# A change to a kernel

A Trainium2 kernel in Tile for eight cores. Each change is traced through the code before it is run; then its result is given, and at the end why.

## The inputs

From the reference program:

~~~python
kernel_name = 'mk_early_fusion_d1_tok_img768_r4_15b259'
~~~

The reference program's inputs, by name, type and shape, before any split over the cores:

~~~text
x: bfloat16 [32, 224, 224, 3]
txt: bfloat16 [32, 77, 192]
L0_tok_W: bfloat16 [192, 768]
L0_tok_b: bfloat16 [192]
L0_tok_cls_token: bfloat16 [1, 1, 192]
L0_tok_pos_embed: bfloat16 [1, 197, 192]
L0_attn_Wq: bfloat16 [192, 192]
L0_attn_bq: bfloat16 [192]
L0_attn_Wk: bfloat16 [192, 192]
L0_attn_bk: bfloat16 [192]
L0_attn_Wv: bfloat16 [192, 192]
L0_attn_bv: bfloat16 [192]
L0_attn_Wo: bfloat16 [192, 192]
L0_attn_bo: bfloat16 [192]
L0_ffn_Wsc: bfloat16 [192, 4]
L0_ffn_bsc: bfloat16 [4]
L0_ffn_W1c: bfloat16 [4, 192, 768]
L0_ffn_b1c: bfloat16 [4, 768]
L0_ffn_W2c: bfloat16 [4, 768, 192]
L0_ffn_b2c: bfloat16 [4, 192]
L0_ffn_Wsu: bfloat16 [192, 4]
L0_ffn_bsu: bfloat16 [4]
L0_ffn_W1u: bfloat16 [4, 192, 768]
L0_ffn_b1u: bfloat16 [4, 768]
L0_ffn_W2u: bfloat16 [4, 768, 192]
L0_ffn_b2u: bfloat16 [4, 192]
~~~

## The kernel

This version passes the check below.

~~~python
import numpy as np
import ml_dtypes
import concourse.bass as bass
from concourse import mybir
F32 = mybir.dt.float32
BF = mybir.dt.bfloat16
U16 = mybir.dt.uint16
I32 = mybir.dt.int32
ALU = mybir.AluOpType
ACTF = mybir.ActivationFunctionType
AX = mybir.AxisListType
NB = 4
S = 274
NT = NB * S
TT = 9
TW = TT * 128
D = 192
F = 768
CAP = 2192
NS = 1536
def input_shard_spec():
    return {
        "x": (("core_a", "core_b", "hbm"), None, None, None),
        "txt": (("core_a", "core_b", "hbm"), None, None),
    }
def _tables():
    bf = ml_dtypes.bfloat16
    r = np.arange(128)
    h4, half, j = r // 32, (r % 32) // 16, r % 16
    cs = np.zeros((128, 3, S), np.float32)
    s = np.arange(S, dtype=np.float32)
    for g in range(3):
        d = 64 * g + 16 * h4 + j
        inv = (1.0 / (np.float32(10000.0) ** ((d // 2).astype(np.float32) * 2.0 / D))).astype(np.float32)
        ang = s[None, :] * inv[:, None]
        sgn = np.where(d % 2 == 0, -1.0, 1.0)[:, None]
        cs[:, g, :] = np.where(half[:, None] == 0, np.cos(ang), sgn * np.sin(ang))
    ident = np.eye(128, dtype=np.float32)
    dup = ((r[:, None] // 32 == r[None, :] // 32) & (r[:, None] % 16 == r[None, :] % 16)).astype(np.float32)
    ind = np.zeros((2, TW), np.float32)
    for b in range(NB):
        ind[1, S * b] = 1.0
        ind[0, S * b + 1 : S * b + 197] = 1.0
    valid = np.zeros((128, TT), np.float32)
    tt = np.arange(TT)[None, :]
    valid[:] = ((tt // 3) * 384 + 3 * r[:, None] + tt % 3 < NT).astype(np.float32)
    tb = np.zeros((128, 264), np.float32)
    tb[:, 0:128] = r[:, None] < r[None, :]
    tb[:, 128:256] = r[:, None] % 16 == r[None, :] % 16
    tb[:, 256:264] = r[:, None] // 16 == np.arange(8)[None, :]
    tf = np.zeros((128, 192), np.float32)
    tf[:, 0:96] = 16 * np.arange(96)
    tf[:, 96:112] = np.arange(16) - 7.5
    tf[:, 112:121] = 128 * np.arange(9) - 2
    tf[:, 121:133] = np.arange(12)
    tf[:, 133] = r
    tf[:, 134] = r - 64
    tf[:, 136:154] = np.repeat(128 * (np.arange(9) - 9), 2)
    tf[:, 154:163] = (1 - valid) * 1536 - 7.5
    tf[:, 163:172] = valid
    return (
        cs.astype(bf),
        np.concatenate([ident, dup], 1).astype(bf),
        ind.astype(bf),
        tb.astype(bf),
        tf,
    )
def kernel(tc, ins, outs):
    nc = tc.nc
    out = outs[0]
    I = {k: v[tuple(slice(None) for _ in v.shape)] for k, v in ins.items()}
    cs_np, id_np, ind_np, tb_np, tf_np = _tables()
    cs_d = nc.inline_tensor(cs_np, name="cs_tab")
    id_d = nc.inline_tensor(id_np, name="id_tab")
    ind_d = nc.inline_tensor(ind_np, name="ind_tab")
    tb_d = nc.inline_tensor(tb_np, name="tb_tab")
    tf_d = nc.inline_tensor(tf_np, name="tf_tab")
    with tc.sbuf_pool(name="const", bufs=1) as cp, tc.sbuf_pool(name="work", bufs=3) as wp, tc.psum_pool(
        name="ps", bufs=1
    ) as pp:
        def cols(t):
            return slice(384 * (t // 3) + t % 3, 384 * (t // 3) + 384, 3)
        rot = [["m1"], 0]
        def m1(shape, dt=F32):
            rot[1] += 1
            tag = rot[0][rot[1] % len(rot[0])]
            return pp.tile(shape, dt, tag=tag, bufs=2 if tag == "m1" else 1, name="m1")
        WIDE, NARROW = ["m1", "O", "m1", "L"], ["m1"]
        def s2(shape, dt=F32):
            return pp.tile(shape, dt, tag="s2", bufs=2, name="s2")
        def ol(nm):
            return pp.tile([128, S], F32, tag=nm, bufs=1, name=nm)
        xr = cp.tile([112, 8, 672], BF, name="xr", tag="tB", bufs=1)
        xv = I["x"].rearrange("b (h e i) w c -> (b h e) i (w c)", e=2, i=8)
        idd = cp.tile([128, 256], BF, name="idd")
        ident, dup = idd[:, 0:128], idd[:, 128:256]
        wt = cp.tile([128, 2, F], BF, name="wt")
        wqk = cp.tile([128, 2, 2, D], BF, name="wqk")
        wv = cp.tile([128, 2, D], BF, name="wv")
        cs = cp.tile([128, 3, S], BF, name="cs")
        hb = nc.dram_tensor("hb_scratch", [NT, D], BF)
        hbv = hb[:, :].rearrange("(b s) d -> b s d", b=NB)
        add = cp.tile([128, TT, D], BF, name="add", tag="tG", bufs=1)
        ind = cp.tile([128, TW], BF, name="ind", tag="tH", bufs=1)
        bc = cp.tile([128, D], BF, name="bc")
        wos = cp.tile([128, 3, D], BF, name="wos")
        for q in range(2):
            nc.sync.dma_start(out=xr[:, :, 336 * q : 336 * q + 336], in_=xv[:, :, 336 * q : 336 * q + 336])
        nc.scalar.dma_start(out=idd[:], in_=id_d[:, :])
        nc.scalar.dma_start(out=wt[:, 0, :], in_=I["L0_tok_W"][0:128, :])
        nc.scalar.dma_start(out=wt[0:64, 1, :], in_=I["L0_tok_W"][128:192, :])
        for qk, nm in enumerate("qk"):
            w = I["L0_attn_W" + nm]
            nc.scalar.dma_start(out=wqk[:, 0, qk, :], in_=w[0:128, :])
            nc.sync.dma_start(out=wqk[0:64, 1, qk, :], in_=w[128:192, :])
            nc.sync.dma_start(
                out=wqk[64:65, 1, qk, :], in_=I["L0_attn_b" + nm].rearrange("(o d) -> o d", o=1)
            )
        dm = cp.tile([128, 8], F32, name="dm")
        nc.vector.memset(dm[:], 0.0)
        nc.scalar.preload_act_table_set("natural_log_exp_and_others")
        nc.vector.memset(ind[:], 0.0)
        nc.vector.memset(bc[:], 0.0)
        nc.vector.memset(add[96:128, 6:9, :], 0.0)
        nc.sync.dma_start(out=ind[0:2, :], in_=ind_d[:, :])
        nc.sync.dma_start(out=bc[0:1, :], in_=I["L0_tok_b"].rearrange("(o d) -> o d", o=1))
        nc.sync.dma_start(out=bc[1:2, :], in_=I["L0_tok_cls_token"][0, :, :])
        nc.scalar.dma_start(out=wv[:, 0, :], in_=I["L0_attn_Wv"][0:128, :])
        nc.sync.dma_start(out=wv[0:64, 1, :], in_=I["L0_attn_Wv"][128:192, :])
        nc.sync.dma_start(out=wv[64:65, 1, :], in_=I["L0_attn_bv"].rearrange("(o d) -> o d", o=1))
        nc.sync.dma_start(out=cs[:], in_=cs_d[:, :, :])
        XT = cp.tile([128, 6, TW], BF, name="XT", tag="tA", bufs=1)
        nc.gpsimd.memset(XT[:, :, NT:TW], 0.0)
        XTb = XT[:, :, 0:NT].rearrange("p s (b f) -> p s b f", b=NB)
        nc.gpsimd.memset(XTb[:, :, :, 197:S], 0.0)
        nc.gpsimd.memset(XTb[:, :, :, 0:1], 0.0)
        mhalf = cp.tile([128, 1], F32, name="mhalf")
        nc.gpsimd.memset(mhalf[:], -0.5)
        rk = cp.tile([128, 3, NB, 384], BF, name="rk", tag="tE", bufs=1)
        vt = cp.tile([128, NB, 3, 208], BF, name="vt", tag="tD", bufs=1)
        nc.vector.memset(vt[:, :, 2, :], 0.0)
        nc.vector.memset(vt[:, :, :, 192:208], 1.0)
        on32 = cp.tile([128, 32], BF, name="on32")
        nc.vector.memset(on32[:], 1.0)
        aT = cp.tile([128, 3, TW], BF, name="aT")
        nc.vector.memset(aT[:, :, NT:TW], 0.0)
        nc.vector.memset(wos[:], 0.0)
        for h4 in range(4):
            nc.sync.dma_start(
                out=wos[32 * h4 : 32 * h4 + 16, :, :],
                in_=I["L0_attn_Wo"].rearrange("(g h j) d -> h j g d", g=3, h=4)[h4],
            )
        nc.sync.dma_start(out=wos[112:113, 2, :], in_=I["L0_attn_bo"].rearrange("(o d) -> o d", o=1))
        NR = 3
        nrs = []
        for i in range(NR):
            n_ = cp.tile([128, 256], BF, name=f"nr{i}")
            nc.vector.memset(n_[:, 192:256], 0.0)
            nc.vector.memset(n_[:, 192:193], 1.0)
            nrs.append(n_)
        wz = cp.tile([128, 512], BF, name="wz")
        nc.vector.memset(wz[:], 0.0)
        rot[0] = WIDE
        for i in range(12):
            wps = m1([128, 512])
            nc.tensor.matmul(wps[:], lhsT=wz[:, 0:128], rhs=wz[:], start=True, stop=True)
        xq = cp.tile([112, 14, 3, 8, 16], BF, name="xq", tag="tC", bufs=1)
        xrv = xr[:].rearrange("p i (w t u) -> p t w i u", t=3, u=16)
        for hf in range(2):
            for th in range(3):
                (nc.gpsimd if th == 2 else nc.vector).tensor_copy(
                    out=xq[:, 7 * hf : 7 * hf + 7, th], in_=xrv[:, th, 7 * hf : 7 * hf + 7]
                )
        nc.gpsimd.dma_start(out=hbv[:, 0:197, :], in_=I["L0_tok_pos_embed"][0:1, :, :].broadcast_to([NB, 197, D]))
        nc.gpsimd.dma_start(out=hbv[:, 197:S, :], in_=I["txt"])
        nc.gpsimd.memset(rk[:, :, :, S:384], 0.0)
        nc.sync.dma_start(
            out=add[:, 0:6, :].rearrange("p (c i) d -> p c (i d)", c=2),
            in_=hb[0:768, :].rearrange("(c p i) d -> p c (i d)", c=2, i=3),
        )
        nc.sync.dma_start(
            out=add[0:109, 6:9, :].rearrange("p i d -> p (i d)"),
            in_=hb[768:1095, :].rearrange("(p i) d -> p (i d)", i=3),
        )
        nc.sync.dma_start(out=add[109:110, 6, :], in_=hb[1095:1096, :])
        wtp = cp.tile([128, 2, 16, 48], BF, name="wtp")
        wtq = cp.tile([128, 2, 3, 16, 16], BF, name="wtq")
        for k, P in ((0, 128), (1, 64)):
            for c in range(3):
                nc.vector.tensor_copy(
                    out=wtp[0:P, k].rearrange("p i (j c) -> p i j c", c=3)[:, :, :, c],
                    in_=wt[0:P, k, 256 * c : 256 * c + 256].rearrange("p (i j) -> p i j", i=16),
                )
            nc.scalar.copy(out=wtq[0:P, k], in_=wtp[0:P, k].rearrange("p i (t u) -> p t i u", t=3))
        ws = cp.tile([128, 6, D], BF, name="ws")
        for th in range(3):
            ps = m1([128, 2, D], BF)
            for e in range(2):
                for k, P in ((0, 128), (1, 64)):
                    nc.tensor.transpose(
                        ps[:, e, 128 * k : 128 * k + P],
                        wtq[0:P, k, th, 8 * e : 8 * e + 8, :].rearrange("p i u -> p (i u)"),
                        ident[0:P, 0:P],
                    )
            nc.scalar.copy(out=ws[:, 2 * th : 2 * th + 2, :], in_=ps[:])
        for hf in range(2):
            for th in range(3):
                ps = s2([128, 7, 112], BF)
                for w in range(7):
                    nc.tensor.transpose(
                        ps[:, w, :], xq[:, 7 * hf + w, th].rearrange("p i u -> p (i u)"), ident[0:112, 0:112]
                    )
                pv = ps[:].rearrange("p w (b h e) -> p e b h w", b=NB, e=2)
                for e in range(2):
                    dst = (
                        XT[:, 2 * th + e, 0:NT]
                        .rearrange("p (b f) -> p b f", b=NB)[:, :, 1:197]
                        .rearrange("p b (h w) -> p b h w", w=14)[:, :, :, 7 * hf : 7 * hf + 7]
                    )
                    if e:
                        nc.scalar.copy(out=dst, in_=pv[:, e])
                    else:
                        nc.vector.tensor_copy(out=dst, in_=pv[:, e])
        sqk = cp.tile([128, 2, 2, 12, 2, 16], BF, name="sqk")
        for kk, P in ((0, 128), (1, 65)):
            sv = wqk[0:P, kk].rearrange("p q (h j) -> p q h j", j=16)
            nc.vector.tensor_copy(out=sqk[0:P, kk, :, :, 0, :], in_=sv)
            for qk in range(2):
                sp_ = wqk[0:P, kk, qk].rearrange("p (h i two) -> p h i two", h=12, two=2)
                op_ = sqk[0:P, kk, qk, :, 1, :].rearrange("p h (i two) -> p h i two", two=2)
                nc.vector.tensor_copy(out=op_[:, :, :, 0], in_=sp_[:, :, :, 1])
                nc.vector.tensor_copy(out=op_[:, :, :, 1], in_=sp_[:, :, :, 0])
        h = cp.tile([128, TT, D], F32, name="h")
        hnT = cp.tile([128, 2, TW], BF, name="hnT")
        qf = cp.tile([128, 3, NT], BF, name="qf", tag="tF", bufs=1)
        lnc = [0]
        def stats(t):
            st_ = wp.tile([128, 6], F32, name="st")
            nc.vector.bn_stats(out=st_[:], in_=h[:, t, :])
            mv = wp.tile([128, 2], F32, name="mv", bufs=4)
            nc.vector.bn_aggr(out=mv[:], in_=st_[:])
            rs = wp.tile([128, 1], F32, name="rs", bufs=4)
            nc.gpsimd.tensor_scalar_add(rs[:], mv[:, 1:2], 1e-5)
            nc.gpsimd.tensor_tensor(out=rs[:], in0=rs[:], in1=mhalf[:], op=ALU.pow)
            return mv, rs
        def norm(t, mvrs, dst):
            mv, rs = mvrs
            nr = nrs[lnc[0] % NR]
            lnc[0] += 1
            nc.vector.tensor_scalar(
                out=nr[:, 0:D], in0=h[:, t, :], scalar1=mv[:, 0:1], scalar2=rs[:], op0=ALU.subtract, op1=ALU.mult
            )
            ps = m1([128, 2, 128], BF)
            nc.tensor.transpose(ps[:, 0, :], nr[:, 0:128], ident)
            nc.tensor.transpose(ps[:, 1, :], nr[:, 128:256], ident)
            nc.scalar.copy(out=dst, in_=ps[:])
        held = {}
        def frontA(t):
            z = m1([128, D])
            for s in range(6):
                nc.tensor.matmul(
                    z[:], lhsT=XT[:, s, cols(t)], rhs=ws[:, s, :], start=(s == 0), stop=False
                )
            nc.tensor.matmul(z[:], lhsT=ind[:, cols(t)], rhs=bc[:], start=False, stop=True)
            nc.vector.tensor_tensor(out=h[:, t, :], in0=z[:], in1=add[:, t, :], op=ALU.add)
            held[t] = stats(t)
        def frontB(t):
            norm(t, held.pop(t), hnT[:, :, cols(t)])
        def proj(b, g, qk):
            ps = m1([128, S])
            for kk, P in ((0, 128), (1, 65)):
                nc.tensor.matmul(
                    ps[:],
                    lhsT=sqk[0:P, kk, qk, 4 * g : 4 * g + 4].rearrange("p h f j -> p (h f j)"),
                    rhs=hnT[0:P, kk, S * b : S * b + S],
                    start=(kk == 0),
                    stop=(kk == 1),
                )
            return ps
        def qproj(b, g):
            ps = proj(b, g, 0)
            nc.vector.tensor_tensor(out=qf[:, g, S * b : S * b + S], in0=ps[:], in1=cs[:, g, :], op=ALU.mult)
        def kproj(b, g):
            ps = proj(b, g, 1)
            kf = wp.tile([128, S], BF, name="kf")
            nc.vector.tensor_tensor(out=kf[:], in0=ps[:], in1=cs[:, g, :], op=ALU.mult)
            held["k", b, g] = kf
        def kdup(b, g):
            ps2 = m1([128, S])
            nc.tensor.matmul(ps2[:], lhsT=dup, rhs=held.pop(("k", b, g))[:], start=True, stop=True)
            nc.scalar.copy(out=rk[:, g, b, 0:S], in_=ps2[:])
        def vproj(b, kt):
            m = min(128, S - 128 * kt)
            ps = m1([128, D])
            for kk, P in ((0, 128), (1, 65)):
                nc.tensor.matmul(
                    ps[0:m, :],
                    lhsT=hnT[0:P, kk, S * b + 128 * kt : S * b + 128 * kt + m],
                    rhs=wv[0:P, kk, :],
                    start=(kk == 0),
                    stop=(kk == 1),
                )
            nc.vector.tensor_copy(out=vt[0:m, b, kt, 0:192], in_=ps[0:m, :])
        OFF = (0, 274, 420)
        pts = {}
        OL = {}
        def score(b, g, hp):
            c0 = S * b
            sp = s2([128, 2, 512])
            for kt in range(3):
                for hh in range(2):
                    r0 = 32 * (2 * hp + hh)
                    n = S - 128 * kt
                    nc.tensor.matmul(
                        sp[:, hh, OFF[kt] : OFF[kt] + n],
                        lhsT=rk[r0 : r0 + 32, g, b, 128 * kt : 128 * kt + 128],
                        rhs=qf[r0 : r0 + 32, g, c0 + 128 * kt : c0 + S],
                        start=True,
                        stop=True,
                        skip_group_check=True,
                    )
            pt = wp.tile([128, 2, 548], BF, name="pt", bufs=4)
            nc.scalar.activation(out=pt[:, :, 0:438], in_=sp[:, :, 0:438], func=ACTF.Exp, scale=0.25)
            pm = pt[:].rearrange("p h (k c) -> p h k c", c=274)[:, :, :, 0:128]
            nc.gpsimd.affine_select(
                out=pm, in_=pm, pattern=[[0, 2], [0, 2], [1, 128]], compare_op=ALU.is_ge, fill=0.0, base=0,
                channel_multiplier=-1,
            )
            pm2 = pt[:, :, 420:438]
            nc.gpsimd.affine_select(
                out=pm2, in_=pm2, pattern=[[0, 2], [1, 18]], compare_op=ALU.is_ge, fill=0.0, base=0,
                channel_multiplier=-1,
            )
            pts[b, g, hp] = pt
        def av(b, g, hp):
            if hp == 0:
                OL[b, g] = (ol("O"), ol("L"))
            O, L = OL[b, g]
            pt = pts.pop((b, g, hp))
            for dst in (O, L):
                for kt in range(3):
                    for hh in range(2):
                        h4 = 2 * hp + hh
                        n = S - 128 * kt
                        c = 16 * (4 * g + h4)
                        nc.tensor.matmul(
                            dst[32 * h4 : 32 * h4 + 32, 128 * kt : S],
                            lhsT=vt[:, b, kt, c : c + 32] if dst is O else on32[:],
                            rhs=pt[:, hh, OFF[kt] : OFF[kt] + n],
                            start=(kt == 0),
                            stop=(kt == 2),
                            skip_group_check=True,
                        )
            if hp == 1:
                del OL[b, g]
                rl = wp.tile([128, S], F32, name="rl")
                nc.scalar.activation(out=rl[:], in_=L[:], func=ACTF.Ln)
                nc.scalar.activation(out=rl[:], in_=rl[:], func=ACTF.Exp, scale=-1.0)
                nc.vector.tensor_tensor(out=aT[:, g, S * b : S * b + S], in0=O[:], in1=rl[:], op=ALU.mult)
        w1a = cp.tile([128, 8, F], BF, name="w1a")
        w1b = cp.tile([65, 8, F], BF, name="w1b")
        w2 = cp.tile([128, 8, 6, D], BF, name="w2")
        b2 = cp.tile([128, 2, D], BF, name="b2")
        wr0 = cp.tile([128, 8], BF, name="wr0")
        wr1 = cp.tile([65, 8], BF, name="wr1")
        tf = cp.tile([128, 192], F32, name="tf")
        tb = cp.tile([128, 264], BF, name="tb")
        on128 = cp.tile([128, 128], BF, name="on128")
        gT = cp.tile([128, 2, TW + 8], BF, name="gT")
        st = cp.tile([128, 2, 4], F32, name="stt")
        lg = cp.tile([128, TT, 2, 4], F32, name="lg")
        tri, msel, m8 = tb[:, 0:128], tb[:, 128:256], tb[:, 256:264]
        hi96, lo16, k9, i12 = tf[:, 0:96], tf[:, 96:112], tf[:, 112:121], tf[:, 121:133]
        pcol, pm64, tcon, inval, valid = tf[:, 133:134], tf[:, 134:135], tf[:, 136:154], tf[:, 154:163], tf[:, 163:172]
        def load_ffn():
            nc.sync.dma_start(out=tf[:], in_=tf_d[:, :])
            nc.sync.dma_start(out=tb[:], in_=tb_d[:, :])
            for ci, c in enumerate("cu"):
                e0 = 4 * ci
                nm = "L0_ffn_Ws" + c
                nc.sync.dma_start(out=wr0[:, e0 : e0 + 4], in_=I[nm][0:128, :])
                nc.sync.dma_start(out=wr1[0:64, e0 : e0 + 4], in_=I[nm][128:192, :])
                nc.sync.dma_start(out=wr1[64:65, e0 : e0 + 4], in_=I["L0_ffn_bs" + c].rearrange("(o e) -> o e", o=1))
                W1 = I["L0_ffn_W1" + c]
                nc.sync.dma_start(out=w1a[:, e0 : e0 + 4, :], in_=W1[:, 0:128, :].rearrange("e k f -> k e f"))
                nc.sync.dma_start(out=w1b[0:64, e0 : e0 + 4, :], in_=W1[:, 128:192, :].rearrange("e k f -> k e f"))
                nc.sync.dma_start(
                    out=w1b[64:65, e0 : e0 + 4, :], in_=I["L0_ffn_b1" + c].rearrange("(o e) f -> o e f", o=1)
                )
                for e in range(4):
                    nc.sync.dma_start(
                        out=w2[:, e0 + e, :, :], in_=I["L0_ffn_W2" + c][e].rearrange("(m p) d -> p m d", p=128)
                    )
                nc.sync.dma_start(out=b2[64:68, ci, :], in_=I["L0_ffn_b2" + c])
        def ffn_consts():
            nc.gpsimd.memset(b2[0:64], 0.0)
            nc.gpsimd.tensor_copy(
                out=b2[0:64, :, 128:192], in_=ident[0:64, 0:64].unsqueeze(1).broadcast_to([64, 2, 64])
            )
            nc.gpsimd.memset(on128[:], 1.0)
            nc.gpsimd.memset(gT[64:128, 1, TW : TW + 2], 1.0)
            nc.gpsimd.memset(gT[:, 0, TW : TW + 2], 0.0)
            nc.gpsimd.memset(gT[0:64, 1, TW : TW + 2], 0.0)
            nc.gpsimd.memset(st[:], 0.0)
        def woA(t):
            z = m1([128, D])
            for g in range(3):
                nc.tensor.matmul(
                    z[:], lhsT=aT[:, g, cols(t)], rhs=wos[:, g, :], start=(g == 0), stop=(g == 2)
                )
            nc.vector.tensor_tensor(out=h[:, t, :], in0=z[:], in1=h[:, t, :], op=ALU.add)
            held["w", t] = stats(t)
        def woB(t):
            norm(t, held.pop(("w", t)), gT[:, :, 128 * t : 128 * t + 128])
        def woC(t):
            ps = m1([128, 8])
            nc.tensor.matmul(ps[:], lhsT=gT[:, 0, 128 * t : 128 * t + 128], rhs=wr0[:], start=True, stop=False)
            nc.tensor.matmul(ps[:], lhsT=gT[0:65, 1, 128 * t : 128 * t + 128], rhs=wr1[:], start=False, stop=True)
            nc.vector.tensor_copy(out=lg[:, t].rearrange("p c e -> p (c e)"), in_=ps[:])
        P = lambda f, *a: (lambda: f(*a))
        def qkv(b):
            return (
                [P(kproj, b, 0), P(qproj, b, 0), P(kdup, b, 0), P(kproj, b, 1), P(qproj, b, 1), P(kdup, b, 1)]
                + [P(kproj, b, 2), P(qproj, b, 2), P(kdup, b, 2)]
                + [P(vproj, b, kt) for kt in range(3)]
            )
        frontA(0)
        frontA(1)
        frontB(0)
        frontA(2)
        frontB(1)
        frontB(2)
        for f in qkv(0):
            f()
        load_ffn()
        ffn_consts()
        nop = [lambda: None]
        def wo3(a, b, c):
            return [P(woA, a), P(woA, b), P(woB, a), P(woA, c), P(woB, b), P(woC, a), P(woB, c), P(woC, b), P(woC, c)]
        def fr3(a, b, c):
            return [P(frontA, a), P(frontA, b), P(frontB, a), P(frontA, c), P(frontB, b), P(frontB, c)]
        fills = [
            fr3(3, 4, 5) + qkv(1),
            fr3(6, 7, 8) + qkv(2),
            nop * 6 + qkv(3)[:6] + wo3(0, 1, 2)[:3] + qkv(3)[6:] + wo3(0, 1, 2)[3:],
            nop * 4 + wo3(3, 4, 5),
        ]
        rot[0] = NARROW
        units = [(b, g, hp) for b in range(NB) for g in range(3) for hp in range(2)]
        LAG = 2
        for k in range(len(units) + LAG):
            if k < len(units):
                score(*units[k])
                fl = fills[units[k][0]]
                i = k % 6
                n = len(fl)
                lo_, hi_ = n * i // 6, n * (i + 1) // 6
                for f in fl[lo_:hi_]:
                    f()
            if k >= LAG:
                av(*units[k - LAG])
        rot[0] = WIDE
        for f in wo3(6, 7, 8):
            f()
        YT = [cp.tile([128, 2, NS + 16], BF, name=f"YT{l}", tag=("tD", "tE")[l], bufs=1) for l in range(2)]
        for l in range(2):
            nc.gpsimd.memset(YT[l][:, :, NS : NS + 16], 0.0)
        mx = cp.tile([128, TT, 2], F32, name="mx")
        nc.vector.tensor_reduce(out=mx[:], in_=lg[:], axis=AX.X, op=ALU.max)
        df = cp.tile([128, TT, 4], F32, name="df")
        nc.vector.tensor_tensor(
            out=df[:], in0=lg[:, :, 0, :], in1=mx[:, :, 0:1].broadcast_to([128, TT, 4]), op=ALU.subtract
        )
        nc.scalar.activation(out=df[:], in_=df[:], func=ACTF.Exp)
        mxb = mx[:].unsqueeze(3).broadcast_to([128, TT, 2, 4])
        eq = cp.tile([128, TT, 2, 4], F32, name="eq")
        nc.vector.tensor_tensor(out=eq[:], in0=lg[:], in1=mxb, op=ALU.is_equal)
        oh = cp.tile([128, TT, 2, 4], BF, name="oh")
        cm = cp.tile([128, TT, 2], F32, name="cm")
        nc.vector.tensor_copy(out=oh[:, :, :, 0], in_=eq[:, :, :, 0])
        nc.vector.tensor_tensor(out=oh[:, :, :, 1], in0=eq[:, :, :, 1], in1=eq[:, :, :, 0], op=ALU.is_gt)
        nc.vector.tensor_tensor(out=cm[:], in0=eq[:, :, :, 1], in1=eq[:, :, :, 0], op=ALU.max)
        nc.vector.tensor_tensor(out=oh[:, :, :, 2], in0=eq[:, :, :, 2], in1=cm[:], op=ALU.is_gt)
        nc.vector.tensor_tensor(out=cm[:], in0=cm[:], in1=eq[:, :, :, 2], op=ALU.max)
        nc.vector.tensor_tensor(out=oh[:, :, :, 3], in0=eq[:, :, :, 3], in1=cm[:], op=ALU.is_gt)
        oh8 = oh[:].rearrange("p t c e -> p t (c e)")
        oh72 = oh[:].rearrange("p t c e -> p (t c e)")
        nc.vector.tensor_tensor(out=oh8, in0=oh8, in1=valid.unsqueeze(2).broadcast_to([128, TT, 8]), op=ALU.mult)
        pc = cp.tile([128, TT], F32, name="pc")
        nc.vector.tensor_reduce(out=pc[:], in_=df[:], axis=AX.X, op=ALU.add)
        nc.vector.reciprocal(out=pc[:], in_=pc[:])
        v4 = cp.tile([128, 4, TT], F32, name="v4")
        ohc = oh[:, :, 0, :].rearrange("p t e -> p e t")
        nc.vector.tensor_tensor(
            out=v4[:], in0=ohc, in1=pc[:].unsqueeze(1).broadcast_to([128, 4, TT]), op=ALU.mult
        )
        every = cp.tile([128, 8, 36], F32, name="every")
        ev = cp.tile([128, 4, 72], F32, name="ev")
        hs = [cp.tile([128, 2, NS], BF, name=f"hs{l}", tag=("tB", "tC")[l], bufs=1) for l in range(2)]
        idx = [cp.tile([128, 96], U16, name=f"idx{l}") for l in range(2)]
        idt = cp.tile([128, TT, 2, 8], U16, name="idt")
        eji = cp.tile([128, 24], I32, name="eji")
        with tc.collective(replica_groups=[list(range(8))], shared_outs=[every[:]], sems=1) as cc:
            (recv,) = cc.sems
            cc.remote_dma_broadcast_einops(
                every[:], v4[:].rearrange("p e t -> p (e t)"), remote_sem=recv, repeat="R p f -> S p R f"
            )
            tot = cp.tile([128, 8], BF, name="tot")
            with nc.allow_low_precision(reason="counts up to 9 are exact in bf16"):
                nc.vector.tensor_reduce(out=tot[:], in_=oh72.rearrange("p (t x) -> p x t", x=8), axis=AX.X, op=ALU.add)
            pr = m1([128, 80])
            nc.tensor.matmul(pr[:, 0:72], lhsT=tri, rhs=oh72, start=True, stop=False, skip_group_check=True)
            for j in range(1, TT):
                nc.tensor.matmul(
                    pr[:, 8 * j : 72], lhsT=on128[:], rhs=oh72[:, 0 : 72 - 8 * j], start=False, stop=(j == TT - 1),
                    skip_group_check=True,
                )
            nc.tensor.matmul(pr[:, 72:80], lhsT=on128[:], rhs=tot[:], start=True, stop=True, skip_group_check=True)
            kc = cp.tile([128, 8, 9], BF, name="kc")
            nc.vector.tensor_tensor(
                out=kc[:], in0=pr[:, 72:80].unsqueeze(2).broadcast_to([128, 8, 9]),
                in1=k9.unsqueeze(1).broadcast_to([128, 8, 9]), op=ALU.is_gt,
            )
            nb = cp.tile([128, 2, 4], F32, name="nb")
            nc.vector.tensor_reduce(out=nb[:].rearrange("p l e -> p (l e)"), in_=kc[:], axis=AX.X, op=ALU.add)
            nc.vector.tensor_copy(out=st[:, :, 1:4], in_=nb[:, :, 0:3])
            nc.vector.tensor_tensor(out=st[:, :, 2:4], in0=st[:, :, 2:4], in1=nb[:, :, 0:2], op=ALU.add)
            nc.vector.tensor_tensor(out=st[:, :, 3:4], in0=st[:, :, 3:4], in1=nb[:, :, 0:1], op=ALU.add)
            t1 = cp.tile([128, TT, 8], F32, name="t1")
            nc.vector.scalar_tensor_tensor(
                out=t1[:], in0=st[:].rearrange("p l e -> p (l e)").unsqueeze(1).broadcast_to([128, TT, 8]),
                scalar=128.0, in1=pr[:, 0:72].rearrange("p (t x) -> p t x", x=8), op0=ALU.mult, op1=ALU.add,
            )
            nc.vector.tensor_tensor(out=t1[:], in0=t1[:], in1=oh8, op=ALU.mult)
            sl = cp.tile([128, TT, 2], F32, name="sl")
            nc.vector.tensor_reduce(
                out=sl[:], in_=t1[:].rearrange("p t (l e) -> p t l e", l=2), axis=AX.X, op=ALU.add
            )
            nc.vector.tensor_tensor(
                out=sl[:], in0=sl[:], in1=inval.unsqueeze(2).broadcast_to([128, TT, 2]), op=ALU.add
            )
            hi = cp.tile([128, TT, 2], F32, name="hi")
            RND = 1.5 * 2.0**27
            nc.vector.tensor_scalar(out=hi[:], in0=sl[:], scalar1=RND, scalar2=RND, op0=ALU.add, op1=ALU.subtract)
            lo = cp.tile([128, TT, 2], F32, name="lo")
            nc.vector.tensor_tensor(out=lo[:], in0=sl[:], in1=hi[:], op=ALU.subtract)
            lo18 = lo[:].rearrange("p t l -> p (t l)")
            A = cp.tile([128, 18, 16], BF, name="A")
            nc.vector.tensor_tensor(
                out=A[:], in0=lo18.unsqueeze(2).broadcast_to([128, 18, 16]),
                in1=lo16.unsqueeze(1).broadcast_to([128, 18, 16]), op=ALU.is_equal,
            )
            AA = cp.tile([128, 18, 2, 16], BF, name="AA")
            nc.vector.tensor_scalar_mul(AA[:, :, 0, :], A[:], pcol)
            nc.vector.tensor_tensor(
                out=AA[:, :, 1, :], in0=A[:], in1=tcon.unsqueeze(2).broadcast_to([128, 18, 16]), op=ALU.mult
            )
            B = [cp.tile([128, TT, 96], BF, name=f"B{l}") for l in range(2)]
            cj = cp.tile([128, 2, 12, 3], F32, name="cj")
            ejf = cp.tile([128, 2, 12], F32, name="ejf")
            for l in range(2):
                nc.vector.tensor_tensor(
                    out=B[l][:], in0=hi[:, :, l : l + 1].broadcast_to([128, TT, 96]),
                    in1=hi96.unsqueeze(1).broadcast_to([128, TT, 96]), op=ALU.is_equal,
                )
                ps = m1([128, 96])
                for t in range(TT):
                    nc.tensor.matmul(
                        ps[0:32, :], lhsT=AA[:, 2 * t + l].rearrange("p a b -> p (a b)"), rhs=B[l][:, t, :],
                        start=(t == 0), stop=(t == TT - 1),
                    )
                lim = wp.tile([32, 96], BF, name="lim")
                nc.vector.tensor_copy(out=lim[:], in_=ps[0:32, :])
                ps = m1([128, 96])
                nc.tensor.matmul(ps[:], lhsT=msel[0:32, :], rhs=lim[:], start=True, stop=True)
                nc.vector.tensor_scalar(
                    out=idx[l][:], in0=ps[:], scalar1=float(TW), scalar2=None, op0=ALU.add
                )
                for q in range(2):
                    for k in range(2):
                        nc.gpsimd.indirect_copy(
                            hs[l][:, k, 768 * q : 768 * q + 768], gT[:, k, 0 : TW + 2], idx[l][:, 48 * q : 48 * q + 48],
                            i_know_this_is_slow=True,
                        )
                if l == 0:
                    nc.vector.tensor_tensor(
                        out=cj[:], in0=i12.unsqueeze(1).unsqueeze(3).broadcast_to([128, 2, 12, 3]),
                        in1=st[:, :, 1:4].unsqueeze(2).broadcast_to([128, 2, 12, 3]), op=ALU.is_ge,
                    )
                    nc.vector.tensor_reduce(out=ejf[:], in_=cj[:], axis=AX.X, op=ALU.add)
                    nc.vector.tensor_copy(out=eji[:, 0:12], in_=ejf[:, 0, :])
                    nc.vector.tensor_scalar_add(eji[:, 12:24], ejf[:, 1, :], 4.0)
            for l in range(2):
                nc.gpsimd.tensor_scalar(
                    out=YT[l][64:128, 1, 0:NS].rearrange("p (j s) -> p j s", s=128),
                    in0=ejf[64:128, l, :].unsqueeze(2).broadcast_to([64, 12, 128]),
                    scalar1=pm64[64:128], scalar2=None, op0=ALU.is_equal,
                )
            RL = cp.tile([128, 2, 18, 8], BF, name="RL")
            m8b = m8.unsqueeze(1).broadcast_to([128, 18, 8])
            nc.vector.tensor_tensor(
                out=RL[:, 0], in0=lo18.unsqueeze(2).broadcast_to([128, 18, 8]), in1=m8b, op=ALU.mult
            )
            nc.vector.tensor_tensor(
                out=RL[:, 1], in0=hi[:].rearrange("p t l -> p (t l)").unsqueeze(2).broadcast_to([128, 18, 8]),
                in1=m8b, op=ALU.mult,
            )
            ps = m1([128, 144])
            for k in range(2):
                nc.tensor.matmul(
                    ps[:], lhsT=msel, rhs=RL[:, k].rearrange("p a b -> p (a b)"), start=(k == 0), stop=(k == 1)
                )
            nc.vector.tensor_scalar(
                out=idt[:].rearrange("p t l s -> p (t l s)"), in0=ps[:], scalar1=7.5, scalar2=None,
                op0=ALU.add,
            )
            cc.wait_inc(recv, 16, acquire=[every[:]])
        nc.vector.tensor_copy(
            out=ev[:].rearrange("p e (r t) -> p e r t", r=8),
            in_=every[:].rearrange("p r (e t) -> p e r t", e=4),
        )
        cand = cp.tile([128, 4], F32, name="cand")
        nc.vector.memset(cand[:], 0.5)
        NIT = 24
        def bisect(it):
            w = 2.0 ** (-it - 1)
            cmp_ = wp.tile([128, 4, 72], BF, name="cmp_")
            nc.vector.tensor_tensor(
                out=cmp_[:], in0=ev[:], in1=cand[:].unsqueeze(2).broadcast_to([128, 4, 72]), op=ALU.is_ge
            )
            cnt = wp.tile([128, 4], BF, name="cnt")
            with nc.allow_low_precision(reason="counts up to 72 are exact in bf16"):
                nc.vector.tensor_reduce(out=cnt[:], in_=cmp_[:], axis=AX.X, op=ALU.add)
            ps = m1([128, 4])
            nc.tensor.matmul(ps[:], lhsT=on128[:], rhs=cnt[:], start=True, stop=True)
            stp = wp.tile([128, 4], F32, name="stp")
            nc.vector.tensor_scalar(
                out=stp[:], in0=ps[:], scalar1=float(CAP), scalar2=w, op0=ALU.is_ge, op1=ALU.mult
            )
            nc.vector.scalar_tensor_tensor(
                out=cand[:], in0=stp[:], scalar=(-w / 2 if it + 1 < NIT else -w), in1=cand[:], op0=ALU.add, op1=ALU.add
            )
        _, ev_regs = nc.values_load_multi_w_load_instructions(
            eji[0:1, 0:24], engines=[mybir.EngineType.PE], min_val=0, max_val=7,
            skip_runtime_bounds_check_because="a sum of at most three comparisons plus 4 for the second list",
        )
        G = [cp.tile([128, 2, TW], BF, name=f"G{l}", tag=("tG", "tH")[l], bufs=1) for l in range(2)]
        tmp = cp.tile([128, TT, D], F32, name="tmp", tag="tF", bufs=1)
        ga_ = {}
        def stage1(j):
            l, jj = divmod(j, 12)
            p1 = s2([128, 2, 512])
            pf = p1[:].rearrange("p a b -> p (a b)")
            v = ev_regs[j]
            x0 = hs[l][:, 0, 128 * jj : 128 * jj + 128]
            x1 = hs[l][0:65, 1, 128 * jj : 128 * jj + 128]
            for m in range(6):
                o = pf[:, 128 * m : 128 * m + 128]
                nc.tensor.matmul(
                    o, lhsT=w1a[:, bass.ds(v, 1), 128 * m : 128 * m + 128].rearrange("p a b -> p (a b)"), rhs=x0,
                    start=True, stop=False, skip_group_check=True,
                )
                nc.tensor.matmul(
                    o, lhsT=w1b[:, bass.ds(v, 1), 128 * m : 128 * m + 128].rearrange("p a b -> p (a b)"), rhs=x1,
                    start=False, stop=True, skip_group_check=True,
                )
            ga = wp.tile([128, 6, 128], BF, name="ga")
            nc.scalar.activation(out=ga[:].rearrange("p a b -> p (a b)"), in_=pf[:, 0:768], func=ACTF.Gelu)
            ga_[j] = ga
        yb_ = {}
        def stage2(j):
            ga = ga_.pop(j)
            Y = m1([128, D])
            for m in range(6):
                nc.tensor.matmul(
                    Y[:], lhsT=ga[:, m, :], rhs=w2[:, bass.ds(ev_regs[j], 1), m, :].rearrange("p a b -> p (a b)"),
                    start=(m == 0), stop=(m == 5),
                )
            yb = wp.tile([128, D], BF, name="yb")
            nc.scalar.copy(out=yb[:], in_=Y[:])
            yb_[j] = yb
        def stage3(j):
            l, jj = divmod(j, 12)
            yb = yb_.pop(j)
            pt_ = m1([128, 2, 128], BF)
            nc.tensor.transpose(pt_[:, 0, :], yb[:, 0:128], ident)
            nc.tensor.transpose(pt_[0:64, 1, :], yb[:, 128:192], ident)
            nc.vector.tensor_copy(out=YT[l][:, 0, 128 * jj : 128 * jj + 128], in_=pt_[:, 0, :])
            nc.vector.tensor_copy(out=YT[l][0:64, 1, 128 * jj : 128 * jj + 128], in_=pt_[0:64, 1, :])
            if jj == 11:
                for q in range(2):
                    for k in range(2):
                        nc.gpsimd.indirect_copy(
                            G[l][:, k, 576 * q : 576 * q + 576], YT[l][:, k, :], idq[l][:, 36 * q : 36 * q + 36],
                            i_know_this_is_slow=True,
                        )
        idq = []
        for l in range(2):
            q_ = cp.tile([128, 72], U16, name=f"idq{l}")
            nc.vector.tensor_copy(out=q_[:].rearrange("p (t s) -> p t s", s=8), in_=idt[:, :, l, :])
            idq.append(q_)
        def back(l, t):
            z = m1([128, D])
            nc.tensor.matmul(
                z[:], lhsT=G[l][0:68, 1, 128 * t : 128 * t + 128], rhs=b2[0:68, l, :], start=True, stop=False,
                skip_group_check=True,
            )
            nc.tensor.matmul(
                z[:, 0:128], lhsT=G[l][:, 0, 128 * t : 128 * t + 128], rhs=ident, start=False, stop=True,
                skip_group_check=True,
            )
            return z
        for j in range(26):
            if j < 24:
                stage1(j)
            if 1 <= j < 25:
                stage2(j - 1)
            if j >= 2:
                stage3(j - 2)
            if j < NIT:
                bisect(j)
            if 16 <= j < 25:
                z = back(0, j - 16)
                nc.vector.tensor_tensor(out=tmp[:, j - 16, :], in0=z[:], in1=h[:, j - 16, :], op=ALU.add)
        dl = cp.tile([128, 4, TT], F32, name="dl")
        nc.vector.tensor_tensor(
            out=dl[:], in0=v4[:], in1=cand[:].unsqueeze(2).broadcast_to([128, 4, TT]), op=ALU.is_lt
        )
        nc.vector.tensor_tensor(out=dl[:], in0=dl[:], in1=ohc, op=ALU.mult)
        dr = cp.tile([128, TT], F32, name="dr")
        nc.vector.tensor_reduce(out=dr[:], in_=dl[:].rearrange("p e t -> p t e"), axis=AX.X, op=ALU.add)
        mine = cp.tile([128, TT, D], BF, name="mine")
        gath = cp.tile([128, 8, TT, D], BF, name="gath", tag="tA", bufs=1)
        for t in range(TT):
            z = back(1, t)
            nc.vector.scalar_tensor_tensor(
                out=mine[:, t, :], in0=z[:], scalar=dr[:, t : t + 1], in1=tmp[:, t, :], op0=ALU.mult, op1=ALU.add
            )
        ov = out[:, :, :].rearrange("b s d -> (b s) d").rearrange("(r n) d -> n r d", r=8)
        with tc.collective(replica_groups=[list(range(8))], shared_outs=[gath[:]], sems=3) as cc:
            for q in range(3):
                cc.remote_dma_broadcast_einops(
                    gath[:, :, 3 * q : 3 * q + 3, :], mine[:, 3 * q : 3 * q + 3, :], remote_sem=cc.sems[q],
                    repeat="R p t f -> S p R t f",
                )
            for q in range(3):
                cc.wait_inc(cc.sems[q], 16, acquire=[gath[:, :, 3 * q : 3 * q + 3, :]])
                n = (128, 128, 109)[q]
                half = n // 2
                for i, (p0, p1) in enumerate(((0, half), (half, n))):
                    (nc.sync, nc.scalar)[i].dma_start(
                        out=ov[384 * q + 3 * p0 : 384 * q + 3 * p1].rearrange("(p i) r d -> p r (i d)", i=3),
                        in_=gath[p0:p1, :, 3 * q : 3 * q + 3, :].rearrange("p r t d -> p r (t d)"),
                    )
            nc.sync.dma_start(out=ov[1095:1096], in_=gath[109:110, :, 6, :])
~~~

## The check

Each version is built for the chip and then run in the instruction-level simulator with its race detector on. The run must end, and the outputs must be finite and agree with the reference within bounds. A version can fail by a data race, a semaphore race, a deadlock, NaN or inf, wrong values, a read of memory that it has not written, or a refusal by the build. The simulator fills memory that was never written with NaN and refuses most reads of bytes that still belong to an earlier tile. Tile gives a tile its slot at its first write; tiles of one tag take their slots in the order in which the code first writes them, while other ready work may be reordered; a deadlock over slots is found when the kernel is built. The race detector takes semaphore waits and drains, with what follows from them, as order. Queue order serves between TensorE's matmuls and transposes, except in the row-tile case below; on another engine it does not order a compute instruction's write after an earlier compute instruction's read, whatever the distance. It also counts as data races, when nothing orders them, two engines on one PSUM bank and 32-partition quadrant, reads included; two matmuls from different row tiles of one tiling mode into one bank and quadrant; and two Pool instructions in which different Q7 cores both read or both write the same 16 partitions, the cores being counted from each operand's start partition. A wait on an engine's compute instruction covers its earlier compute instructions. Most reads of SBUF or PSUM bytes last written under another tensor's name are refused, padding included.

## Change 1, to the kernel above

~~~diff
--- before.py
+++ after.py
@@ -303,7 +303,6 @@
             nc.vector.tensor_copy(out=vt[0:m, b, kt, 0:192], in_=ps[0:m, :])
         OFF = (0, 274, 420)
         pts = {}
-        OL = {}
         def score(b, g, hp):
             c0 = S * b
             sp = s2([128, 2, 512])
@@ -332,31 +331,26 @@
                 channel_multiplier=-1,
             )
             pts[b, g, hp] = pt
-        def av(b, g, hp):
-            if hp == 0:
-                OL[b, g] = (ol("O"), ol("L"))
-            O, L = OL[b, g]
-            pt = pts.pop((b, g, hp))
-            for dst in (O, L):
+        def av(b, g):
+            O, L = ol("O"), ol("L")
+            pt = [pts.pop((b, g, hp)) for hp in range(2)]
+            for dst in (L, O):
                 for kt in range(3):
-                    for hh in range(2):
-                        h4 = 2 * hp + hh
+                    for h4 in range(4):
                         n = S - 128 * kt
                         c = 16 * (4 * g + h4)
                         nc.tensor.matmul(
                             dst[32 * h4 : 32 * h4 + 32, 128 * kt : S],
                             lhsT=vt[:, b, kt, c : c + 32] if dst is O else on32[:],
-                            rhs=pt[:, hh, OFF[kt] : OFF[kt] + n],
+                            rhs=pt[h4 // 2][:, h4 % 2, OFF[kt] : OFF[kt] + n],
                             start=(kt == 0),
                             stop=(kt == 2),
                             skip_group_check=True,
                         )
-            if hp == 1:
-                del OL[b, g]
-                rl = wp.tile([128, S], F32, name="rl")
-                nc.scalar.activation(out=rl[:], in_=L[:], func=ACTF.Ln)
-                nc.scalar.activation(out=rl[:], in_=rl[:], func=ACTF.Exp, scale=-1.0)
-                nc.vector.tensor_tensor(out=aT[:, g, S * b : S * b + S], in0=O[:], in1=rl[:], op=ALU.mult)
+            rl = wp.tile([128, S], F32, name="rl")
+            nc.scalar.activation(out=rl[:], in_=L[:], func=ACTF.Ln)
+            nc.scalar.activation(out=rl[:], in_=rl[:], func=ACTF.Exp, scale=-1.0)
+            nc.vector.tensor_tensor(out=aT[:, g, S * b : S * b + S], in0=O[:], in1=rl[:], op=ALU.mult)
         w1a = cp.tile([128, 8, F], BF, name="w1a")
         w1b = cp.tile([65, 8, F], BF, name="w1b")
         w2 = cp.tile([128, 8, 6, D], BF, name="w2")
@@ -424,14 +418,6 @@
                 + [P(kproj, b, 2), P(qproj, b, 2), P(kdup, b, 2)]
                 + [P(vproj, b, kt) for kt in range(3)]
             )
-        frontA(0)
-        frontA(1)
-        frontB(0)
-        frontA(2)
-        frontB(1)
-        frontB(2)
-        for f in qkv(0):
-            f()
         load_ffn()
         ffn_consts()
         nop = [lambda: None]
@@ -439,26 +425,32 @@
             return [P(woA, a), P(woA, b), P(woB, a), P(woA, c), P(woB, b), P(woC, a), P(woB, c), P(woC, b), P(woC, c)]
         def fr3(a, b, c):
             return [P(frontA, a), P(frontA, b), P(frontB, a), P(frontA, c), P(frontB, b), P(frontB, c)]
+        def mix(a, b):
+            o = []
+            n = max(len(a), len(b))
+            for i in range(n):
+                o += a[len(a) * i // n : len(a) * (i + 1) // n] + b[len(b) * i // n : len(b) * (i + 1) // n]
+            return o
+        for f in fr3(0, 1, 2) + mix(qkv(0), fr3(3, 4, 5)):
+            f()
         fills = [
-            fr3(3, 4, 5) + qkv(1),
-            fr3(6, 7, 8) + qkv(2),
-            nop * 6 + qkv(3)[:6] + wo3(0, 1, 2)[:3] + qkv(3)[6:] + wo3(0, 1, 2)[3:],
+            mix(qkv(1), fr3(6, 7, 8)),
+            qkv(2),
+            qkv(3)[:8] + wo3(0, 1, 2)[:3] + qkv(3)[8:] + wo3(0, 1, 2)[3:],
             nop * 4 + wo3(3, 4, 5),
         ]
         rot[0] = NARROW
         units = [(b, g, hp) for b in range(NB) for g in range(3) for hp in range(2)]
-        LAG = 2
-        for k in range(len(units) + LAG):
+        for k in range(len(units) + 2):
             if k < len(units):
                 score(*units[k])
                 fl = fills[units[k][0]]
                 i = k % 6
                 n = len(fl)
-                lo_, hi_ = n * i // 6, n * (i + 1) // 6
-                for f in fl[lo_:hi_]:
+                for f in fl[n * i // 6 : n * (i + 1) // 6]:
                     f()
-            if k >= LAG:
-                av(*units[k - LAG])
+            if k >= 3 and k % 2:
+                av(*units[k - 2][:2])
         rot[0] = WIDE
         for f in wo3(6, 7, 8):
             f()
~~~

### Trace

1. The hunks in order.
   - `OL = {}` is removed.
   - `av(b, g, hp)` becomes `av(b, g)`. One call takes PSUM tags O and L, pops both `pt` tiles, runs L before O with order kt, h4, and always ends with Ln, Exp and the multiply into `aT`.
   - The straight-line fronts and `qkv(0)` ahead of `load_ffn()` go.
   - `mix` is added. The fronts for 0-5 and `qkv(0)` now run after `ffn_consts()`, still under WIDE.
   - `fills` is regrouped, and the `nop * 6` of entry 2 goes.
   - The loop drops `LAG` and calls `av` only on odd k >= 3.

2. Names. `OL`, `LAG`, `lo_` and `hi_` have no later use in the printed code; the later `lo` and `hi` are their own tiles. `mix` uses local `n` and `o`. `P = lambda f, *a` stands before `qkv`, and `fr3` is defined before `for f in fr3(0, 1, 2) + mix(...)`. This closes.

3. The `av` trips. `units[k-2]` for odd k has hp = 1.
   - k = 3 gives units[1], so `av(0,0)`.
   - k = 13 gives units[11] = (1,2,1), so `av(1,2)`.
   - k = 19 gives units[17], so `av(2,2)`.
   - k = 25 gives units[23], so `av(3,2)`.
   
   The range ends at 25, so that is twelve calls, one per (b, g). k = 24 does nothing. No group is missed or repeated.

4. Does `pt`, with `bufs=4`, hold enough? By the end of score at k = 3, units 0, 1, 2 and 3 hold all four slots. `av(0,0)` at k = 3 frees 0 and 1. k = 4 takes a freed slot, and k = 5 holds 2, 3, 4, 5 before `av(0,1)` frees two. A fifth tile is never asked for before the two readers that free one are written. Of the scores, `av(0,0)` needs only the Exp and selects of units 0 and 1, so the wait of score(4) on it has no way back. The four slots are exactly enough, with no cycle.

5. O and L slots. `O, L = ol("O"), ol("L")` names O first, but L is written first. They are different tags, so each tag keeps its own code order.
   
   The next L write waits for the Ln of the previous group, and the next O write for the multiply. The multiply needs `rl`, which comes from L, already complete. None of these needs a later TensorE instruction of the next group. `rl` rotates over 3. The earlier WIDE tiles that borrowed O and L are, the never-read warm-up `wps` tiles aside, each filled and evacuated inside one function or its paired copy. Closed.

6. Accumulation inside one bank. For L the order is kt = 0 on h4 = 0..3, then kt = 1, then kt = 2.
   
   The h4 outputs are partitions 32*h4 to 32*h4+31, one quadrant each. The Trainium skill's PSUM page gives the zero region as the bank times the quadrants written, and says groups in different quadrants are independent. Thus `start=(kt == 0)` on h4 = 1 does not clear quadrant 0. kt = 0 covers columns 0..273, so the kt = 1 columns 128..273 and kt = 2 columns 256..273 add onto set bits.
   
   Are these row tiles that clash? `lhsT` is `vt[:, b, kt, c : c + 32]` or `on32[:]`, always 128 rows, so only column tiles differ. The same skill page allows different column tiles in one bank on disjoint partitions. No conflict.

7. Operands of `rhs`. h4 = 0..3 gives `pt[0][:, 0]`, `pt[0][:, 1]`, `pt[1][:, 0]`, `pt[1][:, 1]`. In score, head r0 = 32*(2*hp+hh) wrote `pt[:, hh]` of unit hp, so h4 = 2*hp + hh agrees.
   
   Column ranges are 0:274, 274:420 and 420:438, all inside the 0:438 that Exp wrote. c reaches 16*11 = 176, and 176 + 32 = 208, the width of `vt`. Values match the former product.

8. Bank collisions. The Ln reads L on ScalarE while TensorE writes O: separate banks by tag. The multiply reads O on VectorE while the next `av` starts L, again another bank. A next write to the same bank is a new tile that waits for release. This closes by the tags.

9. Does `mix` keep dependencies? `qkv` has 12 items and `fr3` 6, so n = 12. Slices for the shorter list are 6*i//12 to 6*(i+1)//12, empty on even i and one item on odd i; all 6 appear in order.
   
   `qkv(0)` reads `hnT` columns 0..273, made by `fr3(0, 1, 2)` (0..383), which run first. The mixed `fr3(3, 4, 5)` write 384..767, disjoint. `qkv(1)` reads 274..547, complete before the loop. `fr3(6, 7, 8)` write 768..1151 beside it, disjoint. `qkv(2)` reads 548..821 and sits in fills[1], after all of fills[0]. Closed.

10. Is each batch ready before score? The slices `n * i // 6` cover the whole list over i = 0..5. `qkv(1)` ends at k = 5 before score at k = 6, `qkv(2)` at k = 11, `qkv(3)` at k = 17. So `rk`, `qf` and `vt` of b are written before units of b. Closed.

11. Does `woA` read `aT` before it is written, now that the nops are gone? fills[2] has 8 + 3 + 4 + 6 = 21 entries, and the first `woA(0)` is index 8.
    - k = 12 runs 0..2, k = 13 runs 3..6, k = 14 runs 7..9.
    - `woA(0)` and `woA(1)` therefore land at k = 14.
    - Tiles 0-2 need columns 0..383, that is b = 0 and b = 1, the last of which is `av(1,2)` at the end of k = 13. One step to spare, in order.
    
    fills[3] has 13 entries, with `woA(3)` at index 4; k = 18 runs 0..1, k = 19 runs 2..3, k = 20 starts at 4. Tiles 3-5 need up to column 767, in b = 2, and `av(2,2)` is at k = 19. Closed. `wo3(6, 7, 8)` follows `av(3,2)` at k = 25 and reads columns of b = 3 plus the padding memset.

12. Rotating small tiles. `mv` and `rs` have 4 slots; within `fr3` or `wo3` at most two tokens sit in `held` at a time, and no list mixes two such chains. `kf` has 3, with one held at once, also across the split `qkv(3)[:8]`, where `kdup(3,2)` comes after three wo items. PSUM `m1` tiles are not held across those functions.

13. The moved `load_ffn()` and `ffn_consts()`. Their targets (`w1a`, `w2`, `b2`, `gT`, `st` and the rest) carry no shared tag, so no slot is stolen. `ident` is loaded earlier. On Pool, the `b2` memset and copy keep start partition 0, as does the preceding `rk` memset. `gT` columns TW and TW+1 are not rewritten by `woB`, which ends at TW. Likely closed.

14. The tag rotation in `m1` is by a call counter. The total number of calls before the last `rot[0] = WIDE` is unchanged, since nops never called it. The long-lived `pr` and the expert loop therefore meet the same tags as before. No new tile or larger shape is added, so space stays.

15. Weighing. No step left a fault. The riskiest access is `woA(0)` reading `aT` for b = 1 one trip after it is written, closed by `if k >= 3 and k % 2: av(*units[k - 2][:2])` running `av(1,2)` at k = 13 ahead of list index 8 at k = 14. Next is the exact use of four `pt` slots, closed in step 4. The forecast is a pass.

Verdict before the run: it passes the check (chance of passing: 91 in 100).

### Result

The version passed the check.

## Why change 1 passed

A near version read memory that it had not written, or went out of bounds:

~~~text
concourse.bass_interp.WorkerFailure: Worker process crashed during simulation: 1 (exit code 1), 2 (exit code 1), 3 (exit code 1), 4 (exit code 1), 5 (exit code 1), 6 (exit code 1), 7 (exit code 1), 8 (exit code 1)
Worker 1 raised RuntimeError: Attempt to read data for sbuf tensor aT_149 (id: 22) accessed memory that's partially uninitialized
(The other workers' errors are in this exception's `raised`, and on stderr.)
~~~

From that version to this one:

~~~diff
--- before.py
+++ after.py
@@ -437,5 +437,5 @@
             mix(qkv(1), fr3(6, 7, 8)),
             qkv(2),
-            qkv(3)[:6] + wo3(0, 1, 2)[:3] + qkv(3)[6:] + wo3(0, 1, 2)[3:],
+            qkv(3)[:8] + wo3(0, 1, 2)[:3] + qkv(3)[8:] + wo3(0, 1, 2)[3:],
             nop * 4 + wo3(3, 4, 5),
         ]
~~~

The easiest place to break was `woA(0)`, which reads every third column of `aT` from 0 to 381. Columns from 274 on belong to b = 1, and its g = 2 part is written only by `av(1, 2)`. That call runs at the end of k = 13, after that trip's fills, because of `if k >= 3 and k % 2:`.

`fills[2]` has 21 entries, so k = 13 runs entries 3 to 6 and k = 14 runs 7 to 9. With `qkv(3)[:8]`, `woA(0)` is entry 8, and so falls in k = 14, after the write.

The near version has the same 21 entries, but `qkv(3)[:6]` makes `woA(0)` entry 6, the last one of k = 13. It is then written before `av(1, 2)`. Its message says "sbuf tensor aT_149" is "partially uninitialized"; the instruction is likely `woA(0)`'s g = 2 matmul. `woA(1)`, entry 7, is already in k = 14.

The deciding rule comes from the code and the check: Tile orders a read only after writes that the code has already emitted, and the simulator refuses most reads of bytes never written, this matmul's among them. In the passing kernel `nop * 6` put `woA(0)` at entry 12 of 27, in k = 14.

On a chip. No chip run of this version is shown, and a pass in the simulator leaves that open.

The trace in hindsight. The forecast was right, and step 11 decided it by counting entry 8 into k = 14, after `av(1,2)`.

Step 10 is false where it says "`qkv(3)` at k = 17": its last item is entry 14 of 21, and k = 16 runs 14 to 16. It still precedes the units of b = 3, from k = 18.

Step 11 is false where it says `wo3(6, 7, 8)` "reads columns of b = 3 plus the padding memset": the range starts at 768, and 768 to 821 are b = 2. `av(2,2)` at k = 19 writes the last of those.

The result settles that the four `pt` slots in step 4 are enough, which is found when the kernel is built, and, for the simulator, the interleaved quadrants in step 6. No finding rested on left-out lines.

To carry over. When filler work is regrouped between loop trips, recompute from the list's length which trip each consumer lands in, and compare it with the trip, and the place within it, where the last producer of its columns is emitted.
